# A change to a kernel

A Trainium2 kernel in Tile for eight cores. Each change is traced through the code before it is run; then its result is given, and at the end why.

## The inputs

From the reference program:

~~~python
kernel_name = 'mk_seq_postln_d1_jaxref_r4_c571bc'
~~~

The reference program's inputs, by name, type and shape, before any split over the cores:

~~~text
L0_attn_x: bfloat16 [2, 2048, 256]
L0_attn_w_qkv: bfloat16 [256, 16, 192]
L0_attn_b_qkv: bfloat16 [16, 192]
L0_attn_w_out: bfloat16 [16, 64, 256]
L0_attn_b_out: bfloat16 [256]
L0_ffn_w1_w: bfloat16 [1024, 256]
L0_ffn_w1_s: bfloat16 [1024]
L0_ffn_w2_w: bfloat16 [1024, 256]
L0_ffn_w2_s: bfloat16 [1024]
L0_ffn_h1_w: bfloat16 [1024, 1024]
L0_ffn_h1_s: bfloat16 [1024]
L0_ffn_h2_w: bfloat16 [1024, 1024]
L0_ffn_h2_s: bfloat16 [1024]
L0_ffn_w3_w: bfloat16 [256, 1024]
L0_ffn_w3_s: bfloat16 [256]
~~~

## The kernel

This version passes the check below.

~~~python
import collections
import contextlib
import math
import ml_dtypes
import numpy as np
import concourse.bass as bass
from concourse import mybir
from concourse.masks import make_identity
BF = mybir.dt.bfloat16
F32 = mybir.dt.float32
ACT = mybir.ActivationFunctionType
OP = mybir.AluOpType
PSUM = bass.MemoryType.PSUM
G8 = [list(range(8))]
S, DM, H, DH = 2048, 256, 16, 64
QT = 512
NC = S // QT
LIM = 30.0
QSCALE = 1.0 / math.sqrt(192.0)
EPS = 1e-5
def input_shard_spec():
    return {
        "L0_ffn_w1_w": (("core_a", "core_b", "hbm"), None),
        "L0_ffn_w2_w": (("core_a", "core_b", "hbm"), None),
        "L0_ffn_h1_w": (("core_a", "core_b", "hbm"), None),
        "L0_ffn_h2_w": (("core_a", "core_b", "hbm"), None),
        "L0_ffn_w3_w": (None, ("core_a", "core_b", "hbm")),
    }
GROUPS = ((0, 4), (4, 8), (12, 8), (20, 2))
def _bf(a):
    return np.asarray(a, dtype=np.float32).astype(ml_dtypes.bfloat16)
def _rope_tables():
    inv = 1.0 / 10000.0 ** (np.arange(0, DH, 2, dtype=np.float64) / DH)
    fr = np.outer(inv, np.arange(S, dtype=np.float64))
    cos = np.tile(np.cos(fr), (4, 1))
    sin = np.tile(np.sin(fr), (4, 1))
    t = np.stack([cos, sin], axis=1).reshape(128, 2, NC, QT).transpose(0, 2, 1, 3)
    return _bf(np.ascontiguousarray(t))
def _slopes():
    start = 2.0 ** (-(2.0 ** (-(math.log2(H) - 3))))
    return np.array([start * start**i for i in range(H)], dtype=np.float64) * 8.0
def _alibi_rows():
    slopes = _slopes()
    pos = np.arange(S)
    lo, hi = (pos % 128).astype(np.float64), (pos // 128 * 128).astype(np.float64)
    one = np.ones(S)
    t = np.zeros((8, 8, 4, 2, S), dtype=np.float64)
    for core in range(8):
        for h in range(4):
            sl = slopes[4 * h + core % 4]
            s1 = float(_bf([sl])[0])
            s2 = float(_bf([sl - s1])[0])
            for j, s in enumerate((s1, s2)):
                t[core, 4 * j + 0, h] = [s * one, hi]
                t[core, 4 * j + 1, h] = [s * one, lo]
                t[core, 4 * j + 2, h] = [-hi, s * one]
                t[core, 4 * j + 3, h] = [-lo, s * one]
    return _bf(t)
def _rotation():
    t = np.zeros((128, 128))
    for m in range(128):
        t[m ^ 32, m] = 1.0 if m & 32 else -1.0
    return _bf(t)
def _step_rows():
    t = np.zeros((16, 2, QT))
    for a in range(16):
        t[a, 0, 0 : 8 * a] = -30000.0
        t[a, 1, 8 * a : 8 * a + 8] = 1.0
    return _bf(t)
def _decay_tables():
    slopes = _slopes()
    p = np.arange(128)
    ev = np.ones((8, 128, 16, 2), dtype=np.float64)
    fq = np.zeros((8, 128, 4), dtype=np.float64)
    for core in range(8):
        s2, s3 = slopes[8 + core % 4], slopes[12 + core % 4]
        for kb in range(16):
            if kb < 12:
                ev[core, :, kb, 0] = np.exp(s2 * (128 * (kb - 12) + p))
            ev[core, :, kb, 1] = np.exp(s3 * (128 * (kb - 12) + p) - 10.0)
        for i in range(4):
            fq[core, :, i] = np.exp(-s2 * (128 * i + p))
    fq = np.where(fq < 1e-37, 0.0, fq)
    ev = np.where(ev < 1e-37, 0.0, ev)
    return _bf(ev.reshape(8, 128, 32)), fq.astype(np.float32)
REACH = (1, 2, 5, 16)
assert all(
    math.exp(2 * LIM - s * (128 * r + 1)) / (1 - math.exp(-s)) < 2.0**-24
    for r, s in zip(REACH[:3], _slopes()[3:12:4])
)
def kernel(tc, ins, outs):
    nc = tc.nc
    out = outs[0]
    x, wqkv, bqkv = ins["L0_attn_x"], ins["L0_attn_w_qkv"], ins["L0_attn_b_qkv"]
    rope_d = nc.inline_tensor(_rope_tables(), name="ropetab")
    alibi_d = nc.inline_tensor(_alibi_rows(), name="alibitab")
    rot_d = nc.inline_tensor(_rotation(), name="rottab")
    step_d = nc.inline_tensor(_step_rows(), name="steptab")
    ev_t, fq_t = _decay_tables()
    ev_d = nc.inline_tensor(ev_t, name="evtab")
    fq_d = nc.inline_tensor(fq_t, name="fqtab")
    P = tc.tile_pool
    stack = contextlib.ExitStack()
    cst = stack.enter_context(P(name="const", bufs=1))
    wk = stack.enter_context(P(name="work", bufs=2))
    attstack = contextlib.ExitStack()
    att = attstack.enter_context(P(name="att", bufs=1))
    att2 = attstack.enter_context(P(name="att2", bufs=2))
    pp = attstack.enter_context(P(name="probs", bufs=4))
    vps = attstack.enter_context(P(name="vps", bufs=1))
    w = xb = rope = QK = V = wqk = None
    xsrc = x[:].rearrange("b (c t p) d -> b c p t d", c=NC, p=128)
    def load_w():
        nonlocal w
        w = att.tile([128, 2, 4, 192], BF, name="w")
        wsrc = wqkv[:].rearrange("(k p) (h g) f -> g k p h f", p=128, g=4)
        for k in range(2):
            (nc.sync, nc.scalar)[k].dma_start(out=w[:, k], in_=wsrc[bass.ds(group, 1), k].squeeze(0))
    def load_rope():
        nonlocal rope
        rope = att.tile([128, NC, 2, QT], BF, name="rope")
        nc.scalar.dma_start(out=rope[:, 0], in_=rope_d[:, 0])
    def load_x(chunks=range(NC)):
        nonlocal xb, QK, V, wqk
        if 0 in chunks:
            xb = [att.tile([128, 4, DM], BF, name=f"xb{c}") for c in range(NC)]
            QK = att.tile([128, 2, NC, 2, QT], BF, name="QK")
        for c in chunks:
            nc.sync.dma_start(out=xb[c][:], in_=xsrc[bass.ds(batch, 1), c].squeeze(0))
            if c:
                (nc.scalar if c < 2 else nc.gpsimd).dma_start(out=rope[:, c], in_=rope_d[:, c])
        if NC - 1 not in chunks:
            return
        V = att.tile([128, 16, 4, 65], BF, name="V")
        nc.gpsimd.memset(V[:, :, :, 64:65], 1.0)
        wqk = att.tile([128, 2, 4, 4, 32], BF, name="wqk")
    def load_wn(k):
        nc.vector.tensor_copy(
            wn[:, k].rearrange("p a r (j e) -> p a r j e", j=2),
            w[:, k, :, 0:128].rearrange("p (r j) (a e) -> p a r j e", j=2, a=2),
        )
    def load_wqk():
        for k in range(2):
            nc.scalar.copy(wqk[:, k], w[:, k, :, 0:128].rearrange("p h (s d) -> p s h d", d=32))
    warm = att.tile([128, 256], BF, name="warm")
    nc.vector.memset(warm[:], 0.0)
    load_rope()
    pid = nc.partition_id()
    batch, group = pid // 4, pid % 4
    bsrc = bqkv[:].rearrange("(h g) f -> g h f", g=4)[bass.ds(group, 1)].squeeze(0)
    bqn = cst.tile([4, 2, 64], BF, name="bqn")
    for a in range(2):
        nc.gpsimd.dma_start(
            out=bqn[2 * a : 2 * a + 2],
            in_=bsrc[:, 64 * a : 64 * a + 64].rearrange("(p j) e -> p j e", j=2),
        )
    load_x(range(1))
    load_w()
    spare = att.tile([128, 1], F32, name="spare")
    nc.scalar.activation(spare[:], warm[:, 0:1], ACT.Exp)
    rotm = att.tile([128, 128], BF, name="rotm")
    nc.scalar.dma_start(out=rotm[:], in_=rot_d[:])
    bqk = cst.tile([4, 4, 32], BF, name="bqk")
    nc.scalar.dma_start(out=bqk[:], in_=bsrc[:, 0:128].rearrange("h (s d) -> s h d", d=32))
    bvr = cst.tile([2, 2, 64], BF, name="bvr")
    nc.scalar.dma_start(out=bvr[:], in_=bsrc[:, 128:192].rearrange("(p j) d -> p j d", j=2))
    ident = cst.tile([128, 128], BF, name="ident")
    make_identity(nc, ident[:])
    nones = att.tile([128, 2, 128], BF, name="nones")
    nc.gpsimd.memset(nones[:], 0.0)
    for h in range(4):
        nc.gpsimd.memset(nones[32 * h : 32 * h + 32, 0, 32 * h : 32 * h + 32], 7.125)
        nc.gpsimd.memset(nones[32 * h : 32 * h + 32, 1, 32 * h : 32 * h + 32], 0.037109375)
    nones64 = att.tile([128, 2, 128], BF, name="nones64")
    nc.gpsimd.memset(nones64[:], 0.0)
    for j in range(2):
        nc.gpsimd.memset(nones64[64 * j : 64 * j + 64, 0, 64 * j : 64 * j + 64], 7.125)
        nc.gpsimd.memset(nones64[64 * j : 64 * j + 64, 1, 64 * j : 64 * j + 64], 0.037109375)
    causal = att.tile([128, 128], BF, name="causal")
    nc.gpsimd.memset(causal[:], 3e38)
    nc.gpsimd.affine_select(
        causal[:], causal[:], pattern=[[1, 128]], base=0, channel_multiplier=-1, compare_op=OP.is_ge, fill=0.0
    )
    ones = cst.tile([128, 1], BF, name="ones")
    nc.gpsimd.memset(ones[:], 1.0)
    nhalf = cst.tile([128, 1], F32, name="nhalf")
    nc.gpsimd.memset(nhalf[:], -0.5)
    load_x(range(1, NC))
    wn = att.tile([128, 2, 2, 2, 128], BF, name="wn")
    AUG = att.tile([128, 2, 2, QT], BF, name="AUG")
    asrc = alibi_d[bass.ds(pid, 1)].squeeze(0).rearrange("r (p j) s t -> j r p s t", j=2)
    for j in range(2):
        for p in range(2):
            if (p, j) != (1, 1):
                nc.sync.dma_start(out=AUG[64 * j : 64 * j + 8, p], in_=asrc[j, :, p, :, 0:QT])
                nc.sync.dma_start(out=AUG[64 * j + 8 : 64 * j + 24, p], in_=step_d[:])
    ev = att.tile([128, 16, 2], BF, name="ev")
    nc.sync.dma_start(out=ev[:].rearrange("p a h -> p (a h)"), in_=ev_d[bass.ds(pid, 1)].squeeze(0))
    fq = att.tile([128, 4], F32, name="fq")
    nc.sync.dma_start(out=fq[:], in_=fq_d[bass.ds(pid, 1)].squeeze(0))
    wsh = att.tile([128, 2560], BF, name="wsh")
    nc.gpsimd.dma_start(out=wsh[:, 0:256], in_=ins["L0_ffn_w1_w"][:])
    nc.gpsimd.dma_start(out=wsh[:, 256:512], in_=ins["L0_ffn_w2_w"][:])
    nc.gpsimd.dma_start(out=wsh[:, 512:1536], in_=ins["L0_ffn_h1_w"][:])
    nc.gpsimd.dma_start(out=wsh[:, 1536:2560], in_=ins["L0_ffn_h2_w"][:])
    w3sh = att.tile([128, 2, 128], BF, name="w3sh")
    nc.gpsimd.dma_start(out=w3sh[:], in_=ins["L0_ffn_w3_w"][:].rearrange("(a p) i -> p a i", p=128))
    s3 = cst.tile([128, DM], BF, name="s3")
    nc.gpsimd.dma_start(out=s3[:], in_=ins["L0_ffn_w3_s"][:].partition_broadcast(128))
    srow = cst.tile([32, 128], BF, name="srow")
    for i, n in enumerate(("w1", "w2", "h1", "h2")):
        nc.gpsimd.dma_start(out=srow[8 * i : 8 * i + 8], in_=ins[f"L0_ffn_{n}_s"][:].rearrange("(j p) -> j p", p=128))
    wo = cst.tile([128, 4, 2, DM], BF, name="wo")
    wosrc = ins["L0_attn_w_out"][:].rearrange("(p j g) d m -> j p d g m", p=2, j=2)
    for j in range(2):
        for p in range(2):
            nc.gpsimd.dma_start(out=wo[64 * j : 64 * j + 64, :, p], in_=wosrc[j, p])
    bo = cst.tile([128, DM], BF, name="bo")
    nc.gpsimd.dma_start(out=bo[:], in_=ins["L0_attn_b_out"][:].partition_broadcast(128))
    xo = cst.tile([128, NC, DM], BF, name="xo")
    osrc = x[:].rearrange("b (c s t) d -> b s t c d", c=NC, s=8)
    for b in range(2):
        nc.sync.dma_start(out=xo[64 * b : 64 * b + 64], in_=osrc[b, bass.ds(pid, 1)].squeeze(0))
    bnd = cst.tile([128, NC + 2], F32, name="bnd")
    alpha = cst.tile([128, NC + 2], F32, name="alpha")
    recvb = [cst.tile([128, 8, 2, 66 if c == 3 else 64], BF, name=f"rb{c}") for c in range(NC)]
    wT = att.tile([128, 22, 128], BF, name="wT")
    wAll = [cst.tile([128, 8, n, 128], BF, name=f"wAll{i}") for i, (_, n) in enumerate(GROUPS)]
    x1 = cst.tile([128, NC, DM], BF, name="x1")
    x1T = cst.tile([128, 2, 512], BF, name="x1T")
    hA = cst.tile([128, 8, 512], BF, name="hA")
    z = cst.tile([128, 8, 256], BF, name="z")
    bq = cst.tile([128, 4], F32, name="bq")
    bvT = cst.tile([128, 2], F32, name="bvT")
    bqN = cst.tile([128, 4], F32, name="bqN")
    scl = cst.tile([128, 32], F32, name="scl")
    csl = cst.tile([128, 16], F32, name="csl")
    psum = contextlib.ExitStack()
    psm = psum.enter_context(P(name="psm", bufs=2, space=PSUM))
    pss = psum.enter_context(P(name="pss", bufs=2, space=PSUM))
    pso = psum.enter_context(P(name="pso", bufs=1, space=PSUM))
    def f_bq2():
        pt = psm.tile([128, 4], BF, name="misc")
        nc.tensor.transpose(pt[:], bqk[:].rearrange("s h d -> s (h d)"), ident[0:4, 0:4])
        nc.vector.tensor_scalar(bq[:, 0:2], pt[:, 0:2], QSCALE, None, op0=OP.mult)
        nc.vector.tensor_copy(bq[:, 2:4], pt[:, 2:4])
        pv = psm.tile([128, 2], BF, name="misc")
        nc.tensor.transpose(pv[:], bvr[:].rearrange("p j d -> p (j d)"), ident[0:2, 0:2])
        nc.vector.tensor_copy(bvT[:], pv[:])
    def f_bq():
        pn = psm.tile([128, 4], BF, name="misc")
        nc.tensor.transpose(pn[:], bqn[:].rearrange("s j e -> s (j e)"), ident[0:4, 0:4])
        nc.vector.tensor_scalar(bqN[:, 0:2], pn[:, 0:2], QSCALE, None, op0=OP.mult)
        nc.vector.tensor_copy(bqN[:, 2:4], pn[:, 2:4])
    def f_scl():
        pt = psm.tile([128, 32], BF, name="misc")
        nc.tensor.transpose(pt[:], srow[:], ident[0:32, 0:32])
        nc.vector.tensor_copy(scl[:], pt[:])
        nc.vector.tensor_scalar(csl[:, 0:8], scl[:, 0:8], 0.5, None, op0=OP.mult)
        nc.vector.tensor_tensor(csl[:, 8:16], csl[:, 0:8], scl[:, 8:16], op=OP.mult)
        nc.gpsimd.tensor_tensor(xo[:], xo[:], bo[:].unsqueeze(1).to_broadcast([128, NC, DM]), op=OP.add)
    xT, E, SQ, R, VP = {}, {}, {}, {}, {}
    def f_xT(c, eng=None):
        xT[c] = att2.tile([128, 2, QT], BF, name="xT")
        pt = psm.tile([128, 2, QT], BF, name="misc")
        for t in range(4):
            for k in range(2):
                nc.tensor.transpose(pt[:, k, 128 * t : 128 * t + 128], xb[c][:, t, 128 * k : 128 * k + 128], ident[:])
        if eng is nc.scalar:
            nc.scalar.copy(xT[c][:], pt[:])
        else:
            nc.vector.tensor_copy(xT[c][:], pt[:])
    def qk_mm(c, s, pq):
        for k in range(2):
            nc.tensor.matmul(pq, wqk[:, k, s].rearrange("p h d -> p (h d)"), xT[c][:, k], start=k == 0, stop=k == 1)
    def qk_evac(c, s, pq):
        if c not in E:
            E[c] = att2.tile([128, 4, QT], BF, name="E")
        nc.scalar.activation(E[c][:, s], pq, ACT.Identity, bias=bq[:, s : s + 1], scale=QSCALE if s < 2 else 1.0)
    def f_qk(c, s):
        pq = psm.tile([128, QT], F32, name="misc")
        qk_mm(c, s, pq[:])
        qk_evac(c, s, pq[:])
    def f_qk2(c, a):
        pq = pss.tile([128, 2, 512], F32, name="Sp")
        for f in (qk_mm, qk_evac):
            for b in range(2):
                f(c, 2 * a + b, pq[:, b])
    def f_sq(c, a, eng):
        if c not in SQ:
            SQ[c] = att.tile([128, 4, QT], BF, name="sq")
        d, e = SQ[c][:, 2 * a : 2 * a + 2], E[c][:, 2 * a : 2 * a + 2]
        if eng is nc.scalar:
            nc.scalar.activation(d, e, ACT.Square)
        else:
            eng.tensor_tensor(d, e, e, op=OP.mult)
    def guard(i, pn):
        nc.vector.reduce_max(bnd[:, i : i + 1], pn, axis=mybir.AxisListType.X)
        m = wk.tile([128, 1], F32, name="lim")
        nc.vector.tensor_scalar(m[:], bnd[:, i : i + 1], LIM, 1.0 / LIM, op0=OP.max, op1=OP.mult)
        nc.vector.reciprocal(alpha[:, i : i + 1], m[:])
    def f_norm(c):
        pn = psm.tile([128, QT], F32, name="misc")
        for s_ in range(4):
            nc.tensor.matmul(pn[:], nones[:, s_ // 2], SQ[c][:, s_], start=s_ == 0, stop=s_ == 3)
        guard(c + 2, pn[:])
    pre = {}
    def banks(pool):
        if pool is pss:
            t = pool.tile([128, 2, 512], F32, name="Sp")
            return [t[:, 0], t[:, 1]]
        return [pool.tile([128, 512], F32, name="misc")[:] for _ in range(2)]
    def n_proj(c, a, pool):
        pq = banks(pool)
        e = pre[c, "E", a] = hA[:, 2 * a : 2 * a + 2]
        for p in range(2):
            for k in range(2):
                nc.tensor.matmul(pq[p], wn[:, k, a, p], xT[c][:, k], start=k == 0, stop=k == 1)
        if (c, a) == (0, 1):
            f_bq()
        for p in range(2):
            nc.scalar.activation(
                e[:, p], pq[p], ACT.Identity, bias=bqN[:, 2 * a + p : 2 * a + p + 1], scale=QSCALE if a == 0 else 1.0
            )
    def n_cos(c, a):
        t = pre[c, "cos", a] = hA[:, 4 + 2 * a : 6 + 2 * a]
        nc.vector.tensor_tensor(t, pre[c, "E", a], rope[:, c, 0:1].to_broadcast([128, 2, QT]), op=OP.mult)
    def n_sq(c, a, eng):
        if c not in SQ:
            SQ[c] = att.tile([128, 4, QT], BF, name="sq")
        e = pre[c, "E", a]
        eng.tensor_tensor(SQ[c][:, 2 * a : 2 * a + 2], e, e, op=OP.mult)
    def n_rot(c, a, pool):
        pr = banks(pool)
        r = pre[c, "rot", a] = z[:, 4 * a : 4 * a + 4].rearrange("p (r b) t -> p r (b t)", r=2)
        for p in range(2):
            nc.tensor.matmul(pr[p], rotm[:], pre[c, "E", a][:, p], start=True, stop=True)
        for p in range(2):
            nc.scalar.copy(r[:, p], pr[p])
    def n_sin(c, a):
        r, t = pre[c, "rot", a], pre[c, "cos", a]
        nc.vector.tensor_tensor(r, r, rope[:, c, 1:2].to_broadcast([128, 2, QT]), op=OP.mult)
        nc.vector.tensor_tensor(r, r, t, op=OP.add)
    def n_norm(c, p):
        pn = psm.tile([128, QT], F32, name="misc")
        for a in range(2):
            nc.tensor.matmul(pn[:], nones64[:, a], SQ[c][:, 2 * a + p], start=a == 0, stop=a == 1)
        guard(2 * c + p, pn[:])
    def n_scale(c, p):
        for a in (1, 0):
            nc.vector.tensor_scalar(
                QK[:, p, c, a], pre[c, "rot", a][:, p], alpha[:, 2 * c + p : 2 * c + p + 1], None, op0=OP.mult
            )
    def f_trig(c, a):
        if c not in R:
            R[c] = att2.tile([128, 2, 2, QT], BF, name="R")
        e = E[c][:, 2 * a : 2 * a + 2]
        tcos = att2.tile([128, 2, QT], BF, name="tcos")
        tsin = att2.tile([128, 2, QT], BF, name="tsin")
        nc.vector.tensor_tensor(tcos[:], e, rope[:, c, 0:1].to_broadcast([128, 2, QT]), op=OP.mult)
        nc.vector.tensor_tensor(tsin[:], e, rope[:, c, 1:2].to_broadcast([128, 2, QT]), op=OP.mult)
        nc.vector.tensor_tensor(R[c][:, 0, a], tcos[:, 0], tsin[:, 1], op=OP.subtract)
        nc.vector.tensor_tensor(R[c][:, 1, a], tcos[:, 1], tsin[:, 0], op=OP.add)
    def f_scale(c, a):
        nc.vector.tensor_scalar(R[c][:, :, a], R[c][:, :, a], alpha[:, c + 2 : c + 3], None, op0=OP.mult)
    def f_move(c, sl=slice(0, 2), other=None):
        for h in (2, 3, 0, 1):
            p, j = h // 2, h % 2
            for half in range(2):
                lo = 64 * j + 32 * half
                eng = other if other and half else nc.sync
                eng.dma_start(out=QK[lo : lo + 32, p, c, sl], in_=R[c][32 * h : 32 * h + 32, half, sl])
    def f_rope(c, guarded=True, trig=True):
        if trig:
            f_trig(c, 1)
            f_trig(c, 0)
        if guarded:
            f_norm(c)
        if guarded:
            f_scale(c, 1)
            f_scale(c, 0)
        f_move(c)
    def f_v(c, t2, eng=None):
        pv = psm.tile([128, 2, 4, 64], F32, name="misc")
        for i in range(2):
            t = 2 * t2 + i
            for k in range(2):
                nc.tensor.matmul(
                    pv[:, i], xT[c][:, k, 128 * t : 128 * t + 128], w[:, k, :, 128:192], start=k == 0, stop=k == 1
                )
        dst = V[:, 4 * c + 2 * t2 : 4 * c + 2 * t2 + 2, :, 0:64]
        if eng is nc.scalar:
            nc.scalar.copy(dst, pv[:])
        else:
            nc.vector.tensor_copy(dst, pv[:])
    def f_decay(c, g):
        if c not in VP:
            VP[c] = vps.tile([128, 4 * c + 4, 2, 65], BF, name=f"VP{c}")
        lo = 12 - 4 * c + 4 * g
        hs = slice(0 if g < c and c - g < 3 else 1, 2)
        n = hs.stop - hs.start
        nc.gpsimd.tensor_tensor(
            VP[c][:, 4 * g : 4 * g + 4, hs], V[:, 4 * g : 4 * g + 4, 2 + hs.start : 4],
            ev[:, lo : lo + 4, hs].unsqueeze(3).to_broadcast([128, 4, n, 65]), op=OP.mult,
        )
    def f_wtrans(g):
        m = min(4, 22 - 4 * g)
        pt = psm.tile([128, 4, 128], BF, name="misc")
        for i in range(m):
            j = 4 * g + i
            src = wsh[:, 128 * j : 128 * j + 128] if j < 20 else w3sh[:, j - 20]
            nc.tensor.transpose(pt[:, i], src, ident[:])
        if g < 5:
            nc.scalar.copy(wT[:, 4 * g : 4 * g + m], pt[:, 0:m])
        else:
            nc.vector.tensor_tensor(
                wT[:, 20:22], pt[:, 0:2], s3[:].rearrange("p (a f) -> p a f", a=2), op=OP.mult
            )
    On, SB = {}, {}
    def f_otrans(c, hp):
        pt = psm.tile([128, QT], BF, name="misc")
        for i in range(4):
            nc.tensor.transpose(
                pt[:, 128 * i : 128 * i + 128],
                On[c][:, i, 2 * hp : 2 * hp + 2, :].rearrange("p h d -> p (h d)"),
                ident[:],
            )
        if c not in SB:
            SB[c] = att2.tile([128, 8, 2, 66 if c == 3 else 64], BF, name="sendb3" if c == 3 else "sendb")
        if c == 3 and hp == 0:
            nc.gpsimd.memset(SB[c][:, :, 0, 64:66], 0.0)
        if c == 3 and hp == 1:
            top = wk.tile([128, 1], F32, name="top")
            nc.vector.reduce_max(top[:], bnd[:], axis=mybir.AxisListType.X)
            nc.vector.tensor_scalar(
                SB[c][:, :, 1, 64:66], top[:].unsqueeze(2).to_broadcast([128, 8, 2]), LIM, None, op0=OP.is_gt
            )
        nc.vector.tensor_scalar(
            SB[c][:, :, hp, 0:64], pt[:].rearrange("p (s t) -> p s t", s=8), bvT[:, hp : hp + 1], None, op0=OP.add
        )
    def finish_head(c, h, O):
        if c not in On:
            On[c] = att2.tile([128, 4, 4, DH], BF, name="On")
        Ov = O[:, 0:260].rearrange("p (q e) -> p q e", e=65)
        rec = wk.tile([128, 4], F32, name="rec")
        nc.vector.reciprocal(rec[:], Ov[:, :, 64])
        nc.vector.tensor_tensor(
            On[c][:, :, h, :], Ov[:, :, 0:64], rec[:].unsqueeze(2).to_broadcast([128, 4, 64]), op=OP.mult
        )
    def layernorm(dst, src):
        st = wk.tile([128, 6], F32, name="st")
        nc.vector.bn_stats(st[:], src)
        mv = wk.tile([128, 2], F32, name="mv")
        nc.vector.bn_aggr(mv[:], st[:])
        ve = wk.tile([128, 1], F32, name="ve")
        nc.vector.tensor_scalar(ve[:], mv[:, 1:2], EPS, None, op0=OP.add)
        rs = wk.tile([128, 1], F32, name="rs")
        nc.gpsimd.tensor_tensor(rs[:], ve[:], nhalf[:], op=OP.pow)
        nc.vector.tensor_scalar(dst, src, mv[:, 0:1], rs[:], op0=OP.subtract, op1=OP.mult)
    def f_post1(c, pool):
        pr = pool.tile([128, DM], F32, name="misc")
        for g in range(4):
            for j in range(2):
                for b in range(2):
                    nc.tensor.matmul(
                        pr[64 * b : 64 * b + 64], recvb[c][:, 4 * b + g, j, 0:64], wo[:, g, j],
                        start=(g, j) == (0, 0), stop=(g, j) == (3, 1),
                    )
        r = wk.tile([128, DM], F32, name="r")
        nc.vector.tensor_tensor(r[:], pr[:], xo[:, c], op=OP.add)
        layernorm(x1[:, c], r[:])
    def f_post2(c, pool):
        pt = pool.tile([128, 2, 128], BF, name="misc")
        for k in range(2):
            nc.tensor.transpose(pt[:, k], x1[:, c, 128 * k : 128 * k + 128], ident[:])
        nc.vector.tensor_copy(x1T[:, :, 128 * c : 128 * c + 128], pt[:])
    def f_w12(o, lo, n, pool):
        p2 = pool.tile([128, 2, 512], F32, name="Sp") if pool is pss else pool.tile([128, 2, 256], F32, name="misc")
        pu, pv = p2[:, 0], p2[:, 1]
        for i, pt in enumerate((pu, pv)):
            for k in range(2):
                nc.tensor.matmul(
                    pt[:, 0:n], wAll[0][:, o, 2 * i + k], x1T[:, k, lo : lo + n],
                    start=k == 0 and (i == 0 or pool is pss), stop=k == 1, skip_group_check=True,
                )
        th = wk.tile([128, 256], BF, name="th")
        nc.scalar.activation(th[:, 0:n], pu[:, 0:n], ACT.Tanh, scale=csl[:, o : o + 1])
        nc.vector.scalar_tensor_tensor(th[:, 0:n], th[:, 0:n], 1.0, pv[:, 0:n], op0=OP.add, op1=OP.mult)
        nc.vector.scalar_tensor_tensor(
            hA[:, o, lo : lo + n], pu[:, 0:n], csl[:, 8 + o : 9 + o], th[:, 0:n], op0=OP.mult, op1=OP.mult
        )
    def a2a(c):
        n = cc.remote_dma_broadcast_einops(
            recvb[c][:], SB[c][:], remote_sem=cc.sems[c], rearrange="R p S j t -> S p R j t"
        )
        cc.wait_inc(cc.sems[c], n, acquire=[recvb[c][:]])
    def f_h1pre(o):
        pu = psm.tile([128, 256], F32, name="misc")
        for k in range(8):
            nc.tensor.matmul(pu[:], wAll[1][:, o, k], hA[:, k, 0:256], start=k == 0, stop=k == 7)
        nc.scalar.activation(z[:, o], pu[:], ACT.Copy, scale=scl[:, 16 + o : 17 + o])
    cc = None
    with tc.collective(replica_groups=G8, shared_outs=[t[:] for t in recvb + wAll], sems=8) as cc:
        def wgather(i):
            lo, n = GROUPS[i]
            k = cc.remote_dma_broadcast_einops(
                wAll[i][:], wT[:, lo : lo + n], remote_sem=cc.sems[4 + i], repeat="R p a f -> S p R a f"
            )
            cc.wait_inc(cc.sems[4 + i], k, acquire=[wAll[i][:]])
        def pieces(c, h, kbs):
            r = []
            for kb in kbs:
                i = max(0, kb - 4 * c)
                r.append((h, kb, i, min(4, kb + REACH[h] + 1 - 4 * c) - i))
            return r
        def bins(c):
            b = 4 * c
            if c == 0:
                half = (
                    [(2, [0]), (2, [1, 3]), (2, [2], 0, [0]), (0, [1, 2]), (0, [3])],
                    [(3, [0]), (3, [1, 3]), (3, [2], 1, [2]), (1, [0, 3]), (1, [1])],
                )
            else:
                far = [(3, [k]) for k in range(b)]
                off = [(2, [b - 5, b - 3])] if c > 1 else [(2, [b - 3])]
                half = (
                    off + [(2, [b - 2]), (2, [b - 1]), (2, [b - 4, b + 2]), (2, [b]), (2, [b + 1, b + 3])]
                    + [(0, [b - 1, b, b + 3]), (0, [b + 1, b + 2])],
                    far + [(3, [b]), (3, [b + 1, b + 3]), (3, [b + 2])]
                    + [(1, [b - 2, b]), (1, [b - 1, b + 2]), (1, [b + 1, b + 3])],
                )
            return [
                [sum((pieces(c, e[k], e[k + 1]) for k in range(0, len(e), 2)), []) for e in hf] for hf in half
            ]
        units, first_unit, left, ends = [], [], {}, {}
        for c in range(NC):
            first_unit.append(len(units))
            b0, b1 = bins(c)
            extra = max(0, len(b1) - len(b0))
            us = [(b1[k], b1[k + 1]) for k in range(0, extra - extra % 2, 2)]
            rest = b1[extra - extra % 2 :]
            us += [(b0[k] if k < len(b0) else [], rest[k]) for k in range(len(rest))]
            for u in us:
                for bank in u:
                    for h, kb, i, n in bank:
                        left[c, h] = left.get((c, h), 0) + 1
                        ends[c, h] = len(units)
                        if kb < 4 * c:
                            left[c, h, "off"] = left.get((c, h, "off"), 0) + 1
                units.append((c, u))
        first_unit.append(len(units))
        Ptile, Obank, late, finished = {}, {}, [], {}
        def scores(u):
            c, banks = units[u]
            Sp = pss.tile([128, 2, 512], F32, name="Sp")
            todo, width = [], []
            for b, bank in enumerate(banks):
                col = 0
                for k, (h, kb, i, n) in enumerate(bank):
                    todo.append((k, b, col, h, kb, i, n))
                    col += 128 * n
                width.append(col)
            todo.sort()
            for k, b, col, h, kb, i, n in todo:
                rows, p = slice(64 * (h % 2), 64 * (h % 2) + 64), h // 2
                aug = h < 2 or (h == 2 and kb >= 4 * c)
                nc.tensor.matmul(
                    Sp[:, b, col : col + 128 * n],
                    QK[rows, p, kb // 4, 1, 128 * (kb % 4) : 128 * (kb % 4) + 128],
                    QK[rows, p, c, 0, 128 * i : 128 * (i + n)],
                    start=col == 0, stop=not aug, skip_group_check=True,
                )
            for k, b, col, h, kb, i, n in todo:
                rows, p = slice(64 * (h % 2), 64 * (h % 2) + 24), h // 2
                if h < 2 or (h == 2 and kb >= 4 * c):
                    d = 128 * (4 * c + i - kb)
                    nc.tensor.matmul(
                        Sp[:, b, col : col + 128 * n], AUG[rows, p, 1, 0:128], AUG[rows, p, 0, d : d + 128 * n],
                        start=False, stop=True, skip_group_check=True,
                    )
            Ptile[u] = pp.tile([128, 2, 512], BF, name="Pt")
            for b in range(2):
                lo, hi = (0, 2) if width[0] == width[1] else (b, b + 1)
                if b < lo or hi == 2 and lo == 0 and b or not width[b]:
                    continue
                nc.scalar.activation(Ptile[u][:, lo:hi, 0 : width[b]], Sp[:, lo:hi, 0 : width[b]], ACT.Exp)
            cols = [sorted(col for k, b, col, h, kb, i, n in todo if b == e and kb >= 4 * c) for e in range(2)]
            with tc.high_priority():
                for col in sorted(set(cols[0] + cols[1])):
                    lo, hi = 0 if col in cols[0] else 1, 2 if col in cols[1] else 1
                    Pd = Ptile[u][:, lo:hi, col : col + 128]
                    nc.vector.tensor_tensor(
                        Pd, Pd, causal[:].unsqueeze(1).to_broadcast([128, hi - lo, 128]), op=OP.min
                    )
        def piece_values(now, c, u, b, col, h, kb, i, n):
            first = (c, h) not in Obank
            if first:
                Obank[c, h] = pso.tile([128, 512], F32, name=f"O{h % 2}")
            O = Obank[c, h]
            scaled = h == 3 or (h == 2 and kb < 4 * c)
            vv = VP[c][:, kb, h - 2] if scaled else V[:, kb, h]
            for t in range(n):
                nc.tensor.matmul(
                    O[:, 65 * (i + t) : 65 * (i + t) + 65], Ptile[u][:, b, col + 128 * t : col + 128 * t + 128], vv,
                    start=first and t == 0, stop=left[c, h] == 1, skip_group_check=True,
                )
            left[c, h] -= 1
            if kb < 4 * c:
                left[c, h, "off"] -= 1
                if h == 2 and not left[c, h, "off"]:
                    with tc.high_priority():
                        Ov = O[:, 0:260].rearrange("p (q e) -> p q e", e=65)
                        nc.vector.tensor_tensor(
                            Ov, Ov, fq[:].unsqueeze(2).to_broadcast([128, 4, 65]), op=OP.mult
                        )
            if not left[c, h]:
                finished[h % 2] = now
                with tc.high_priority():
                    finish_head(c, h, O)
        def values(u):
            c, banks = units[u]
            todo, after = [], []
            for b, bank in enumerate(banks):
                col = 0
                for h, kb, i, n in bank:
                    e = (c, u, b, col, h, kb, i, n)
                    mixed = h == 2 and kb >= 4 * c and left.get((c, h, "off"))
                    (after if mixed else todo).append(e)
                    col += 128 * n
            todo = late + todo
            late[:] = after
            todo.sort(key=lambda e: (ends[e[0], e[4]] > u, (e[0], e[4]) not in Obank))
            for e in todo:
                new = (e[0], e[4]) not in Obank
                if new and finished.get(e[4] % 2, -9) >= u - 1 and u < len(units) - 4:
                    late.append(e)
                    continue
                piece_values(u, *e)
        fill = collections.defaultdict(list)
        def at(u, f, *a):
            fill[u].append((f, a))
        at(0, n_proj, 1, 0, psm), at(0, n_sq, 1, 0, nc.vector), at(0, n_cos, 1, 0)
        at(1, f_v, 1, 0, nc.scalar), at(1, n_rot, 1, 1, psm), at(1, n_sin, 1, 1)
        at(2, n_rot, 1, 0, psm), at(2, f_v, 1, 1), at(2, n_sin, 1, 0)
        at(3, n_norm, 1, 1), at(3, n_scale, 1, 1), at(3, f_xT, 2, nc.scalar)
        at(3, n_norm, 1, 0), at(3, n_scale, 1, 0), at(3, f_bq2), at(3, load_wqk)
        for i, s_ in enumerate((2, 3, 0, 1)):
            at(4 + i // 2, f_qk, 2, s_)
            at(8 + i, f_qk, 3, s_)
        at(5, f_sq, 2, 1, nc.gpsimd), at(5, f_sq, 2, 0, nc.gpsimd)
        at(7, f_rope, 2), at(5, f_v, 2, 0, nc.scalar), at(5, f_v, 2, 1, nc.scalar), at(6, f_xT, 3, nc.scalar)
        at(11, f_sq, 3, 1, nc.gpsimd), at(11, f_sq, 3, 0, nc.gpsimd)
        at(12, f_v, 3, 0, nc.scalar), at(13, f_v, 3, 1, nc.scalar), at(14, f_rope, 3)
        at(1, f_decay, 1, 0), at(2, f_decay, 1, 1)
        for g in range(3):
            at(7 + g, f_decay, 2, g)
        for g in range(4):
            at(14 + g, f_decay, 3, g)
        at(9, f_scl)
        for g in range(6):
            at(3 + g, f_wtrans, g)
        at(4, wgather, 0), at(6, wgather, 1), at(8, wgather, 2), at(9, wgather, 3)
        for c in range(NC):
            done = sorted((max(ends[c, 2 * hp], ends[c, 2 * hp + 1]) + (4 if c < 3 else 3), hp) for hp in range(2))
            for u, hp in done:
                at(u, f_otrans, c, hp)
            at(u, a2a, c)
            if c < 3:
                at(u + (5 if c else 9), f_post1, c, psm), at(u + (8 if c else 12), f_post2, c, psm)
        for o in range(8):
            at(27 + o, f_w12, o, 0, 256, psm)
            at(38 + o // 2, f_w12, o, 256, 128, pss)
            at(min(38 + o, 42), f_h1pre, o)
        with tc.manual_schedule(engines={mybir.EngineType.PE, mybir.EngineType.DVE}):
            for i in range(18):
                pw = psm.tile([128, 256], F32, name="misc")
                nc.tensor.matmul(pw[:], warm[:, 0:128], warm[:], start=True, stop=True)
            with tc.high_priority():
                load_wn(0)
                f_xT(0)
                load_wn(1)
                n_proj(0, 1, pss)
                n_cos(0, 1)
                n_sq(0, 1, nc.vector)
                n_proj(0, 0, pss)
                n_cos(0, 0)
                n_sq(0, 0, nc.vector)
                n_rot(0, 1, pss)
                n_rot(0, 0, pss)
                n_sin(0, 1)
                f_xT(1, nc.scalar)
                n_norm(0, 1)
                n_norm(0, 0)
                n_sin(0, 0)
                n_scale(0, 1)
                n_scale(0, 0)
                f_v(0, 0, nc.scalar)
                n_proj(1, 1, psm)
                n_sq(1, 1, nc.gpsimd)
                n_cos(1, 1)
                f_v(0, 1, nc.scalar)
                f_decay(0, 0)
        with tc.manual_schedule(engines={mybir.EngineType.PE}):
            n = len(units)
            for u in range(n + 5):
                if u < n:
                    scores(u)
                if 0 <= u - 2 < n:
                    values(u - 2)
                for f, a in fill.pop(u, ()):
                    with tc.high_priority() if u < 4 and f in (n_sq, n_cos, n_sin, n_scale, n_norm) else contextlib.nullcontext():
                        f(*a)
            assert not fill, sorted(fill)
    attstack.close()
    psum.close()
    flag = []
    def f_flag(pool):
        bad = cst.tile([128, 1], BF, name="bad")
        nc.vector.tensor_reduce(bad[:], recvb[3][:, :, 1, 64], axis=mybir.AxisListType.X, op=OP.max)
        yield
        pf = pool.tile([1, 1], F32, name="misc")
        nc.tensor.matmul(pf[:], bad[:], ones[:], start=True, stop=True)
        fl = cst.tile([1, 1], mybir.dt.int32, name="flag")
        nc.vector.tensor_copy(fl[:], pf[:])
        yield
        flag.append(nc.values_load(fl[:], min_val=0, max_val=128))
        yield
    def f_h(li, o, lo, n):
        src, dst = ((hA, hB), (hB, hC))[li]
        pu = psf.tile([128, 512], F32, name="misc")
        for k in range(8):
            nc.tensor.matmul(pu[:, 0:n], wAll[1 + li][:, o, k], src[:, k, lo : lo + n], start=k == 0, stop=k == 7)
        sc = 16 + 8 * li + o
        nc.scalar.activation(dst[:, o, lo : lo + n], pu[:, 0:n], ACT.Gelu, scale=scl[:, sc : sc + 1])
    def f_w3(cs, pipelined=False):
        n = len(cs)
        mv = wk.tile([128, n, 2], F32, name=f"mv{n}")
        rr = []
        for i, c in enumerate(cs):
            py = psf.tile([128, DM], F32, name="misc")
            for k in range(8):
                nc.tensor.matmul(
                    py[:], hC[:, k, 128 * c : 128 * c + 128], wAll[3][:, k].rearrange("p a f -> p (a f)"),
                    start=k == 0, stop=k == 7,
                )
            r = ffn.tile([128, DM], F32, name=f"r{c}")
            nc.vector.tensor_tensor(r[:], py[:], x1[:, c], op=OP.add)
            st = wk.tile([128, 6], F32, name="st")
            nc.vector.bn_stats(st[:], r[:])
            nc.vector.bn_aggr(mv[:, i], st[:])
            rr.append(r)
        ve = wk.tile([128, n], F32, name=f"ve{n}")
        nc.vector.tensor_scalar(ve[:], mv[:, :, 1], EPS, None, op0=OP.add)
        rs = wk.tile([128, n], F32, name=f"rs{n}")
        nc.gpsimd.tensor_tensor(rs[:], ve[:], nhalf[:].to_broadcast([128, n]), op=OP.pow)
        for i, c in enumerate(cs):
            y = ffn.tile([128, DM], BF, name=f"y{c}")
            nc.vector.tensor_scalar(
                y[:], rr[i][:], mv[:, i, 0:1], rs[:, i : i + 1], op0=OP.subtract, op1=OP.mult
            )
            k = cc.remote_dma_broadcast_einops(yall[c][:], y[:], remote_sem=cc.sems[c], repeat="R p f -> S p R f")
            cc.wait_inc(cc.sems[c], k, acquire=[yall[c][:]])
            for b in range(2):
                (nc.scalar if b and c == NC - 1 else nc.sync).dma_start(out=ov[b, c], in_=yall[c][64 * b : 64 * b + 64])
    ov = out[:].rearrange("b (c r t) d -> b c t r d", c=NC, r=8)
    @contextlib.contextmanager
    def ffn_stage():
        nonlocal psf, ffn, hB, hC, yall, cc
        with (
            P(name="psf", bufs=8, space=PSUM, reuse_waits="tile") as psf,
            P(name="ffn", bufs=1, reuse_waits="tile") as ffn,
        ):
            hB = ffn.tile([128, 8, 512], BF, name="hB")
            hC = ffn.tile([128, 8, 512], BF, name="hC")
            yall = [ffn.tile([128, 8, DM], BF, name=f"yall{c}") for c in range(NC)]
            with tc.collective(replica_groups=G8, shared_outs=[t[:] for t in yall], sems=4) as cc:
                yield
    psf = ffn = hB = hC = yall = None
    ET = mybir.EngineType
    with ffn_stage(), tc.manual_schedule(engines={ET.PE, ET.DVE, ET.Pool}):
        nc.scalar.activation(hB[:, :, 0:256], z[:], ACT.Gelu)
        for o in range(8):
            f_h(0, o, 256, 128)
            if o == 6:
                f_post1(3, psf)
        flagging = f_flag(psf)
        next(flagging)
        for o in range(8):
            f_h(1, o, 0, 256)
            if o == 1:
                f_post2(3, psf)
            if o > 2:
                f_w12(o - 3, 384, 128, psf)
        f_w12(5, 384, 128, psf)
        next(flagging)
        f_w12(6, 384, 128, psf)
        f_w12(7, 384, 128, psf)
        f_w3((0, 1))
        for o in range(8):
            f_h(1, o, 256, 128)
        for o in range(2):
            f_h(0, o, 384, 128)
        f_w3((2,))
        for o in range(2, 8):
            f_h(0, o, 384, 128)
        for o in range(8):
            f_h(1, o, 384, 128)
        f_w3((3,))
        next(flagging)
    def safe():
        nonlocal att, att2, psm, cc
        with contextlib.ExitStack() as st:
            att = st.enter_context(P(name="satt", bufs=1))
            att2 = st.enter_context(P(name="satt2", bufs=1))
            psm = st.enter_context(P(name="spsm", bufs=2, space=PSUM))
            pss1 = st.enter_context(P(name="spss", bufs=1, space=PSUM))
            pso1 = st.enter_context(P(name="spso", bufs=1, space=PSUM))
            load_w()
            load_rope()
            load_x()
            load_wqk()
            for d in (E, SQ, R, SB):
                d.clear()
            AL = att.tile([8, 4, 2, S], BF, name="AL")
            nc.sync.dma_start(
                out=AL[:].rearrange("r h s t -> r (h s t)"),
                in_=alibi_d[bass.ds(pid, 1)].squeeze(0).rearrange("r h s t -> r (h s t)"),
            )
            maskT = att.tile([128, 128], BF, name="maskT")
            nc.gpsimd.memset(maskT[:], 0.0)
            nc.gpsimd.affine_select(
                maskT[:], maskT[:], pattern=[[-1, 128]], base=0, channel_multiplier=1, compare_op=OP.is_ge, fill=-1e30
            )
            with tc.collective(replica_groups=G8, shared_outs=[t[:] for t in recvb], sems=4) as cc:
                for c in range(NC):
                    f_xT(c)
                    for s_ in range(4):
                        f_qk(c, s_)
                    f_rope(c, False)
                    f_v(c, 0)
                    f_v(c, 1)
                    On[c] = att2.tile([128, 4, 4, DH], BF, name="On")
                    for h in range(4):
                        for i in range(4):
                            qb = 4 * c + i
                            Sp = pss1.tile([128, S], F32, name="S")
                            pr = slice(64 * (h % 2), 64 * (h % 2) + 64)
                            q0 = 128 * qb
                            for ck in range(c + 1):
                                n = QT if ck < c else 128 * (i + 1)
                                k0 = QT * ck
                                nc.tensor.matmul(
                                    Sp[:, k0 : k0 + n],
                                    QK[pr, h // 2, c, 0, 128 * i : 128 * i + 128],
                                    QK[pr, h // 2, ck, 1, 0:n],
                                    start=True, stop=False, skip_group_check=True,
                                )
                                nc.tensor.matmul(
                                    Sp[:, k0 : k0 + n], AL[0:8, h, 0, q0 : q0 + 128], AL[0:8, h, 1, k0 : k0 + n],
                                    start=False, stop=ck < c, skip_group_check=True,
                                )
                            nc.tensor.matmul(
                                Sp[:, 128 * qb : 128 * qb + 128], ident[:], maskT[:], start=False, stop=True,
                                skip_group_check=True,
                            )
                            L = 128 * (qb + 1)
                            nm = wk.tile([128, 1], F32, name="nm")
                            nc.vector.reduce_max(nm[:], Sp[:, 0:L], axis=mybir.AxisListType.X)
                            nc.vector.tensor_scalar(nm[:], nm[:], -1.0, None, op0=OP.mult)
                            Pq = att2.tile([128, S], BF, name="Pq")
                            nc.scalar.activation(Pq[:, 0:L], Sp[:, 0:L], ACT.Exp, bias=nm[:])
                            O = pso1.tile([128, 65], F32, name="O")
                            for k0 in range(0, qb + 1, 8):
                                m = min(8, qb + 1 - k0)
                                pt = pso1.tile([128, 8, 128], BF, name="PT")
                                for j in range(m):
                                    nc.tensor.transpose(pt[:, j], Pq[:, 128 * (k0 + j) : 128 * (k0 + j) + 128], ident[:])
                                PT = att2.tile([128, 8, 128], BF, name="PTs")
                                nc.vector.tensor_copy(PT[:, 0:m], pt[:, 0:m])
                                for j in range(m):
                                    kb = k0 + j
                                    nc.tensor.matmul(O[:], PT[:, j], V[:, kb, h, :], start=kb == 0, stop=kb == qb)
                            rec = wk.tile([128, 1], F32, name="rec1")
                            nc.vector.reciprocal(rec[:], O[:, 64:65])
                            nc.vector.tensor_scalar(On[c][:, i, h, :], O[:, 0:64], rec[:], None, op0=OP.mult)
                    for hp in range(2):
                        f_otrans(c, hp)
                    a2a(c)
                    f_post1(c, psm)
                    f_post2(c, psm)
                for o in range(8):
                    f_w12(o, 0, 256, psm)
                    f_w12(o, 256, 256, psm)
        with ffn_stage():
            for li in range(2):
                for o in range(8):
                    f_h(li, o, 0, 512)
            f_w3((0, 1, 2))
            f_w3((3,))
    with tc.If(flag[0] > 0):
        safe()
    stack.close()
~~~

## The check

Each version is built for the chip and then run in the instruction-level simulator with its race detector on. The run must end, and the outputs must be finite and agree with the reference within bounds. A version can fail by a data race, a semaphore race, a deadlock, NaN or inf, wrong values, a read of memory that it has not written, or a refusal by the build. The simulator fills memory that was never written with NaN and refuses most reads of bytes that still belong to an earlier tile. Tile gives a tile its slot at its first write; tiles of one tag take their slots in the order in which the code first writes them, while other ready work may be reordered; a deadlock over slots is found when the kernel is built.

## Change 1, to the kernel above

~~~diff
--- before.py
+++ after.py
@@ -640,10 +640,10 @@
         def at(u, f, *a):
             fill[u].append((f, a))
         at(0, n_proj, 1, 0, psm), at(0, n_sq, 1, 0, nc.vector), at(0, n_cos, 1, 0)
-        at(1, f_v, 1, 0, nc.scalar), at(1, n_rot, 1, 1, psm), at(1, n_sin, 1, 1)
-        at(2, n_rot, 1, 0, psm), at(2, f_v, 1, 1), at(2, n_sin, 1, 0)
-        at(3, n_norm, 1, 1), at(3, n_scale, 1, 1), at(3, f_xT, 2, nc.scalar)
-        at(3, n_norm, 1, 0), at(3, n_scale, 1, 0), at(3, f_bq2), at(3, load_wqk)
+        at(1, n_rot, 1, 1, psm), at(1, n_sin, 1, 1), at(1, f_v, 1, 0, nc.scalar)
+        at(2, n_rot, 1, 0, psm), at(2, n_norm, 1, 1), at(2, n_norm, 1, 0), at(2, n_sin, 1, 0)
+        at(2, n_scale, 1, 1), at(2, n_scale, 1, 0)
+        at(3, f_v, 1, 1, nc.scalar), at(3, f_xT, 2, nc.scalar), at(3, f_bq2), at(3, load_wqk)
         for i, s_ in enumerate((2, 3, 0, 1)):
             at(4 + i // 2, f_qk, 2, s_)
             at(8 + i, f_qk, 3, s_)
@@ -651,7 +651,7 @@
         at(7, f_rope, 2), at(5, f_v, 2, 0, nc.scalar), at(5, f_v, 2, 1, nc.scalar), at(6, f_xT, 3, nc.scalar)
         at(11, f_sq, 3, 1, nc.gpsimd), at(11, f_sq, 3, 0, nc.gpsimd)
         at(12, f_v, 3, 0, nc.scalar), at(13, f_v, 3, 1, nc.scalar), at(14, f_rope, 3)
-        at(1, f_decay, 1, 0), at(2, f_decay, 1, 1)
+        at(1, f_decay, 1, 0), at(3, f_decay, 1, 1)
         for g in range(3):
             at(7 + g, f_decay, 2, g)
         for g in range(4):
@@ -676,8 +676,11 @@
                 pw = psm.tile([128, 256], F32, name="misc")
                 nc.tensor.matmul(pw[:], warm[:, 0:128], warm[:], start=True, stop=True)
             with tc.high_priority():
+                f_xT(0)
+                for i in range(8):
+                    pw = psm.tile([128, 256], F32, name="misc")
+                    nc.tensor.matmul(pw[:], warm[:, 0:128], warm[:], start=True, stop=True)
                 load_wn(0)
-                f_xT(0)
                 load_wn(1)
                 n_proj(0, 1, pss)
                 n_cos(0, 1)
~~~

### Trace

1. The diff, in order.
 - Hunk 1, trips 1 to 3 of `fill`: trip 1 now queues `n_rot(1,1)` and `n_sin(1,1)` before `f_v(1,0)`. Trip 2 gains both `n_norm(1,*)` and both `n_scale(1,*)`. `f_v(1,1)` goes to trip 3 with `nc.scalar`. Buffers: PSUM tag `misc` (2 slots), `z`, `hA`, `SQ[1]`, `bnd`, `alpha`, `QK[:, :, 1]`, `V[:, 6:8]`.
 - Hunk 2: `f_decay(1,1)` moves from trip 2 to trip 3; it reads `V[:, 4:8]` and writes `VP[1]`.
 - Hunk 3: `f_xT(0)` comes before `load_wn(0)`, and eight more warm matmuls on `misc` follow it.

2. Trip 1. `n_rot(1,1)` reads `pre[1, "E", 1]`, set by `n_proj(1, 1, psm)` in the prologue. Its rotated output goes to `z[:, 4:8]`. The earlier holder, `pre[0, "rot", 1]`, was last read by `n_scale(0,1)` and `n_scale(0,0)`, both earlier in code. `n_sin(1,1)` adds `pre[1, "cos", 1]`, from the prologue's `n_cos(1, 1)`. All dictionary keys exist. `f_v(1,0)` reads `xT[1]` and `w`, both written before. The swap gives nothing a new producer.

3. Trip 2, run by hand. The list is `n_rot(1,0)`, `n_norm(1,1)`, `n_norm(1,0)`, `n_sin(1,0)`, `n_scale(1,1)`, `n_scale(1,0)`.
 Does `n_norm` read a complete `SQ[1]`? For p=1 it reads columns 1 and 3; for p=0, columns 0 and 2. Columns 2:4 come from `n_sq(1, 1, nc.gpsimd)` in the prologue, columns 0:2 from `at(0, n_sq, 1, 0, nc.vector)`. Both precede trip 2, so every byte is written under the name `SQ[1]`.
 Does `n_scale` read finished rotations? It loops `for a in (1, 0)`, so it needs both `n_sin(1,1)` from trip 1 and `n_sin(1,0)`. The latter stands just before it in trip 2. It also reads `alpha[:, 2 * c + p]`, columns 3 and 2, which the two `guard` calls write as `guard(2 * c + p, pn[:])`. Had `n_sin(1,0)` come later, the half-rotated data would have been scaled; the list places it in front.

4. PSUM slots of trip 2. `n_rot(1,0)` takes two `misc` tiles, filling both slots. The next tile, `pn` of `n_norm(1,1)`, must wait until `nc.scalar.copy(r[:, p], pr[p])` has drained the first. Can that copy depend on `pn`? It writes `z[:, 0:4]`, whose prior readers are the `n_scale(0,*)` calls of the prologue, all before it. It needs nothing from `n_norm`. `pn` is then released by `reduce_max` in `guard`, which depends only on that matmul pair. The second `pn` waits for the second rotation's copy. The main block fixes only `engines={mybir.EngineType.PE}`, so VectorE and ScalarE work is taken when ready; the queue's PE order is code order and no arrow points backwards. The chain ends without a cycle.

5. Does high priority disturb this? The wrapper covers `n_norm`, `n_sin`, `n_scale` for `u < 4`, as it did at trip 3. PE order is manual, so tiles of `misc` are first written in code order regardless. The `lim` tag has two buffers, and each `m` is consumed inside its own `guard`.

6. `SQ` tag, one buffer. `SQ[2]` first appears with `at(5, f_sq, 2, 1, nc.gpsimd)`. Readers of `SQ[1]` now finish at trip 2 instead of 3, which only loosens that slot.

7. When is the moved data needed? `bins(0)` gives five bins on each side, so chunk 0 is units 0 to 4 and chunk 1 begins at unit 5. `scores(5)` reads `QK` chunk 1 in trip 5, after trip 2's writes. `values(5)` runs at trip 7, as the loop calls `values(u - 2)`; it reads `V` chunk 1 and `VP[1]`.

8. Hunk 2 and `f_v(1,1)`. In trip 3, `at(3, f_v, 1, 1, nc.scalar)` is appended in an earlier statement than `at(3, f_decay, 1, 1)`, so list order is value first, decay later. Is `V[:, 4:8]` complete? `f_v(1,0)` fills 4:6 in trip 1 and `f_v(1,1)` fills 6:8 in trip 3; column 64 is the memset one. With g equal to c, `f_decay` writes only the h=3 half, and `piece_values` uses `VP` for h=2 only when `kb < 4 * c`, so no unwritten half is read. `f_decay` runs on GpSimd over SBUF operands only. The engine argument makes `nc.scalar.copy(dst, pv[:])` read PSUM and write SBUF, which the Trainium skill's PSUM page permits for ScalarE.

9. `xT` has two buffers. `xT[2]` in trip 3 replaces `xT[0]`, last read by `f_v(0, 1, nc.scalar)` in the prologue. `f_v(1,1)` still uses `xT[1]`, which is replaced only by `f_xT(3)` at trip 6. Trip 3 is early enough, and releases wait on all readers anyway.

10. Hunk 3. PE and VectorE are both in code order there. VectorE runs the `xT[0]` copy, then `load_wn(0)`, then `load_wn(1)`. The copy waits for the transposes, which need `xb[0]` by DMA and `ident` from GpSimd; neither producer waits for `load_wn`. PE's `n_proj(0, 1, pss)` comes after the warm matmuls and needs `wn` and `xT[0]`, both earlier on VectorE. Could the extra `pw` tiles block? `pt` takes one slot, the first `pw` the other. The next tile on `pt`'s slot waits for the VectorE copy, the head of that engine's changed sequence. Every other `pw` has no reader and waits only for PE's own earlier write. `warm` is memset to zero in all 256 columns. Each `pw` is 1 KiB in its own bank, with `start=True`, and its result is not read. The following `f_bq` then finds a freed slot.

11. Shared scratch later: `hA` is rewritten by `f_w12` from trip 27 and `z` by `f_h1pre` from trip 38, far beyond the changed trips.

12. Weighing. The riskiest new access is `n_scale(1,*)` at trip 2, reading `z` and `alpha`; it is closed by `at(2, n_sin, 1, 0)` and the two `n_norm` entries standing ahead of it. Second is the `misc` slot chain, which closes because no drain depends on a later PE instruction. No fault was met, so the forecast is that the version passes with unchanged values.

Verdict before the run: it passes the check (chance of passing: 94 in 100).

### Result

The version passed the check.

## Why change 1 passed

A near version read memory that it had not written, or went out of bounds:

~~~text
concourse.bass_interp.WorkerFailure: Worker process crashed during simulation: 1 (exit code 1), 2 (exit code 1), 3 (exit code 1), 4 (exit code 1), 5 (exit code 1), 6 (exit code 1), 7 (exit code 1), 8 (exit code 1)
Worker 1 raised RuntimeError: Attempt to read data for sbuf tensor V_175 (id: 24) accessed memory that's partially uninitialized
(The other workers' errors are in this exception's `raised`, and on stderr.)
~~~

From that version to this one:

~~~diff
--- before.py
+++ after.py
@@ -184,4 +184,6 @@
     ones = cst.tile([128, 1], BF, name="ones")
     nc.gpsimd.memset(ones[:], 1.0)
+    nhalf = cst.tile([128, 1], F32, name="nhalf")
+    nc.gpsimd.memset(nhalf[:], -0.5)
     load_x(range(1, NC))
     wn = att.tile([128, 2, 2, 2, 128], BF, name="wn")
@@ -451,6 +453,8 @@
         mv = wk.tile([128, 2], F32, name="mv")
         nc.vector.bn_aggr(mv[:], st[:])
+        ve = wk.tile([128, 1], F32, name="ve")
+        nc.vector.tensor_scalar(ve[:], mv[:, 1:2], EPS, None, op0=OP.add)
         rs = wk.tile([128, 1], F32, name="rs")
-        nc.vector.tensor_scalar(rs[:], mv[:, 1:2], EPS, -0.5, op0=OP.add, op1=OP.pow)
+        nc.gpsimd.tensor_tensor(rs[:], ve[:], nhalf[:], op=OP.pow)
         nc.vector.tensor_scalar(dst, src, mv[:, 0:1], rs[:], op0=OP.subtract, op1=OP.mult)
     def f_post1(c, pool):
@@ -648,5 +652,5 @@
         at(11, f_sq, 3, 1, nc.gpsimd), at(11, f_sq, 3, 0, nc.gpsimd)
         at(12, f_v, 3, 0, nc.scalar), at(13, f_v, 3, 1, nc.scalar), at(14, f_rope, 3)
-        at(1, f_decay, 1, 0), at(2, f_decay, 1, 1)
+        at(1, f_decay, 1, 0), at(3, f_decay, 1, 1)
         for g in range(3):
             at(7 + g, f_decay, 2, g)
@@ -749,6 +753,8 @@
             nc.vector.bn_aggr(mv[:, i], st[:])
             rr.append(r)
+        ve = wk.tile([128, n], F32, name=f"ve{n}")
+        nc.vector.tensor_scalar(ve[:], mv[:, :, 1], EPS, None, op0=OP.add)
         rs = wk.tile([128, n], F32, name=f"rs{n}")
-        nc.vector.tensor_scalar(rs[:], mv[:, :, 1], EPS, -0.5, op0=OP.add, op1=OP.pow)
+        nc.gpsimd.tensor_tensor(rs[:], ve[:], nhalf[:].to_broadcast([128, n]), op=OP.pow)
         for i, c in enumerate(cs):
             y = ffn.tile([128, DM], BF, name=f"y{c}")
~~~

The easiest place to break was the second V chunk of chunk 1. The change moves `f_v(1, 1)` to trip 3, so `V[:, 6:8, :, 0:64]` has no writer in code order until then. `f_decay(1, 1)` has g equal to c, so `hs` is `slice(1, 2)` and it reads `V[:, 4:8, 3:4]`, which includes those blocks. Tile derives dependencies from accesses in the order the code traces them: a read traced before any write gets no wait for a later writer.

The line that keeps it right is `at(1, f_decay, 1, 0), at(3, f_decay, 1, 1)`. Within trip 3 the `f_v` entry is appended first, so the read follows the write.

The near version differs here by `at(2, f_decay, 1, 1)`, with `f_v` already at trip 3. Its message, "sbuf tensor V_175 ... partially uninitialized", fits: blocks 4 and 5, and the memset ones column 64, were written; columns 0:64 of blocks 6 and 7 were not. The message does not name the reading instruction; `f_decay(1, 1)` is it, since its entry is the only differing line that touches V. The other differing lines, `nhalf`, `ve` and the GpSimd `pow`, do not touch V.

On a chip. No chip run of this version is shown, and a pass in the simulator leaves that open.

The trace in hindsight. Step 8 decided it: it found `f_v(1,1)` listed before `f_decay(1,1)` in trip 3 and V blocks 4 to 7 complete. Step 12 ranked `n_scale` at trip 2 as the riskiest access, whereas the near version failed on V. Its ordering check there is correct.

Step 10 holds: its "Every other `pw`" leaves out the tile on `pt`'s slot, which the sentence before it says waits for the VectorE copy. Step 7's trips recount: five bins per half, `extra` 0, units 0 to 4, `scores(5)` at trip 5 and `values(5)` at trip 7. Its "it reads `V` chunk 1 and `VP[1]`" is false: unit 5 holds only `h` 3 with `kb` 0 and 1, which read `VP[1]` alone, and because `finished[1]` is 4 `values(5)` puts both pieces in `late`, so `values(6)` reads them at trip 8. The conclusion stands, since these reads come later than the step says. The pass settles the slot-chain doubt of steps 4 and 10.

To carry over. When a fill schedule moves a producer to a later trip, find every reader of those bytes and check that each is still traced after it, including the order of entries inside one trip.
